# A change to a kernel

A Trainium2 kernel in raw Bass. Each change is traced through the code before it is run; then its result is given, and at the end why.

## The inputs

From the reference program:

~~~python
kernel_name = 'mk_adaln_attn_ffn_d1_seqx_r8_e28fe4'
~~~

The reference program's inputs, by name, type and shape:

~~~text
x: float32 [8, 128, 512]
itok_B_3_7: int32 [8]
itok_B_0_23: int32 [8]
L0_cond_weight: float32 [8, 512, 512]
L0_attn_wq: float32 [512, 512]
L0_attn_wk: float32 [128, 512]
L0_attn_wv: float32 [128, 512]
L0_attn_wo: float32 [512, 512]
L0_cond2_W: float32 [512, 512]
L0_cond2_b: float32 [512]
L0_cond2_lora_As: float32 [32, 512, 16]
L0_cond2_lora_Bs: float32 [32, 16, 512]
L0_ffn_gate_q: int32 [1376, 512]
L0_ffn_gate_scale: float32 [1376]
L0_ffn_gate_A: float32 [512, 32]
L0_ffn_gate_B: float32 [32, 1376]
L0_ffn_up_q: int32 [1376, 512]
L0_ffn_up_scale: float32 [1376]
L0_ffn_up_A: float32 [512, 32]
L0_ffn_up_B: float32 [32, 1376]
L0_ffn_down_q: int32 [512, 1376]
L0_ffn_down_scale: float32 [512]
L0_ffn_down_A: float32 [1376, 32]
L0_ffn_down_B: float32 [32, 512]
~~~

## The kernel

This version passes the check below. Parts that the changes do not touch are left out, as marked.

~~~python
from contextlib import ExitStack
import concourse.bass as bass
from concourse import mybir
ALU = mybir.AluOpType
ACT = mybir.ActivationFunctionType
AX_X = mybir.AxisListType.X
F32 = mybir.dt.float32
F32R = mybir.dt.float32r
BF16 = mybir.dt.bfloat16
I32 = mybir.dt.int32
P = 128
H = 512
KB = H // P
B, S = 8, 128
HALVES = 2
NB = B // HALVES
T = NB * S
NH, NKV, HD = 32, 8, 16
GROUPS = NH // NKV
PAIRS = NKV // 2
QK_SCALE = HD ** -0.5
ADAPTERS, SLOTS, R2 = 8, 32, 16
R = 32
I_TILES = 11
IP = I_TILES * P
PROJ = 6
Q_ZERO, Q_STEP, LR_SCALE, LORA_SCALE = 7.5, 0.005, 0.02, 2.0
D_CHUNKS = (I_TILES + 1) // 2
W_CHUNKS = I_TILES + D_CHUNKS
U_CHUNKS = W_CHUNKS - I_TILES % 2
PROJ_BANK = (4, 5, 6, 7, 0, 2)
ROT = 1 + GROUPS
S_BANK = (4, 5, 3)
ST_BANK = (6, 7)
LATE = D_CHUNKS - 3
ORDER = [x for s in range(8 * NB) for x in [("scores", s)] + ([("max", s // 8 - 1)] if s > 8 and s % 8 == 1 else [])]
ORDER.append(("max", NB - 1))
LEAD = 14
ON = NB - 1 + GROUPS
ST_ORDER = [0, 2, 4, 6, 1, 3, 5, 7]
MASKED = -1e30
REC = 0
EVACUATE_AT = 4
SHIFT_AT = 6
RECIPROCALS_AT = (25, 26, 27, 28, 32, 33, 34, 35)
VALUES_AT = (0, 2)
WARM = (8, 12, 12, 3, 2, 10)
def adaln_attn_ffn(nc, xT, ids, cond_w, proj_w, wo_w, c2_w, c2_b, c2_A, c2_B, gu_q, dn_q, scales,
                   gA, uA, gB, uB, dA, dB, rope_tab, causal, eye, key_rows, head_cols, out):
    with ExitStack() as ctx:
        def sb(name, shape, dt):
            return ctx.enter_context(nc.sbuf_tensor(name, shape, dt))
        def sem(name):
            return ctx.enter_context(nc.semaphore(name))
        bank = [ctx.enter_context(nc.psum_tensor(f"bank{k}", [P, T], F32)) for k in range(8)]
        projw = sb("projw", [P, 2, KB, PROJ * P], F32R)
        wow = sb("wow", [P, 2, KB, H], F32R)
        guA = sb("guA", [P, 2, KB, 4, R], F32R)
        guB = sb("guB", [P, 2, IP], F32R)
        dnA = sb("dnA", [P, I_TILES, 4, R], F32R)
        dnB = sb("dnB", [P, H], F32R)
        headsel = sb("headsel", [NH, NKV, P], F32R)
        rope = sb("rope", [P, 2, S], F32)
        maskq = sb("maskq", [P, NB * S], BF16)
        eyef = sb("eyef", [P, P], F32)
        eyeb = sb("eyeb", [P, P], BF16)
        keyrow = sb("keyrow", [P, 4], F32)
        headcol = sb("headcol", [NH, GROUPS], F32)
        headrow = sb("headrow", [NH, NKV], F32)
        ones2 = sb("ones2", [P, 2, 32], F32)
        scale = sb("scale", [P, 2 * I_TILES + KB], F32)
        bias2 = sb("bias2", [P, KB], F32)
        ids_sb = sb("ids_sb", [1, 2 * B], I32)
        xres = sb("xres", [P, KB, T], F32)
        with nc.sbuf_tensor("qlm0", [P, GROUPS, T], F32R) as qlm0:
            pass
        stage = sb("stage", [P, 4, 1024], F32)
        wf = sb("wf", [P, 2, 1024], F32R)
        vpad = sb("vpad", [P, NB, NKV, 32], F32)
        slots = sb("slots", [P, 8, T], F32)
        nrm = sb("nrm", [P, 2, T], F32)
        pv = sb("pv", [P, T], F32)
        khi = sb("khi", [P, 2, T], F32R)
        mx = sb("mx", [P, 2, NKV, GROUPS], F32)
        loraA = sb("loraA", [P, NB, KB, R2], F32)
        loraB = sb("loraB", [P, H], F32)
        lorah = sb("lorah", [P, T], F32)
        xc = sb("xc", [P, 2, KB, T], F32R)
        with nc.sbuf_tensor("rawp", [P, KB, PROJ * P], F32) as raw_proj:
            pass
        arena = sb("arena", [P, 3 * 4096], F32R)
        att = xc
        qhh = arena[:, 0:4096].rearrange("p (t j n) -> p t j n", t=2, j=GROUPS)
        x1 = arena[:, 0:4096].rearrange("p (a k n) -> p a k n", a=2, k=KB)
        khl = arena[:, 4096:8192].rearrange("p (g n) -> p g n", g=NKV)
        ksel = arena[:, 8192:12288].rearrange("p (g n) -> p g n", g=NKV)
# ... lines 97 to 109 left out
        U_SLOT = (2, 3, 6, 7)
        R_SLOT = (2, 4, 5, 6, 7)
        kdup = (slots[:, 3, :], nrm[:, 1, :])
        qlm = (qlm0[:, :, :], wf[:, :, :].rearrange("p a n -> p (a n)").rearrange("p (j n) -> p j n", j=GROUPS))
        def hid(n, part):
            if n < 4:
                return xcf[:, 1024 * n + 512 * part:1024 * n + 512 * part + 512]
            at = (1024 * (n - 4) if n < 8 else 8192 + 1024 * (n - 8)) + 512 * part
            return arena[:, at:at + 512]
        def f(ap):
            return ap.bitcast(F32)
        def wi(m):
            return (m + 2) % 4
        wi_uses = [len([m for m in range(W_CHUNKS) if wi(m) == s]) for s in range(4)]
        def wait_convert(eng, i, m):
            s = wi(m)
            eng.wait_ge(s_wi[s], 16 * (i * wi_uses[s] + m // 4 + 1))
            if 2 <= m < I_TILES + 2:
                eng.wait_ge(s_gu, i * I_TILES + m - 1)
            elif m >= I_TILES + 2:
                eng.wait_ge(s_dn, i * D_CHUNKS + m - I_TILES - 1)
        s_wi = [sem(f"s_wi{n}") for n in range(4)]
        s_gu = sem("s_gu")
        s_dn = sem("s_dn")
        s_wc = [sem(f"s_wc{n}") for n in range(NB)]
        s_x = [sem(f"s_xin{n}") for n in range(NB)]
        s_ids = sem("s_ids")
        s_rawp = [sem(f"s_rawp{n}") for n in range(KB)]
        s_condb = sem("s_condb")
        s_w2raw = sem("s_w2raw")
        s_raw = [sem(f"s_raw{n}") for n in range(4)]
        s_c2 = sem("s_c2")
        s_zeros = sem("s_zeros")
        s_la = sem("s_la")
        s_lb = sem("s_lb")
        s_reshi = sem("s_reshi")
        s_reslo = sem("s_reslo")
        s_w2lo = sem("s_w2lo")
        s_w2hi = sem("s_w2hi")
        s_wf = sem("s_wf")
        s_wfu = sem("s_wfu")
        s_hlo = sem("s_hlo")
        s_t = sem("s_t")
        s_y = sem("s_y")
        s_out = [sem(f"s_out{n}") for n in range(HALVES)]
        s_const = sem("s_const")
        s_projhi = sem("s_projhi")
        s_cond = sem("s_cond")
        s_xchi = sem("s_xchi")
        s_rope = sem("s_rope")
        s_kdup = [sem(f"s_kdup{n}") for n in range(2)]
        s_km = sem("s_km")
        s_sel = sem("s_sel")
        s_ksel = [sem(f"s_ksel{n}") for n in range(2)]
        s_ksin = sem("s_ksin")
        s_krope = sem("s_krope")
        s_projlo = sem("s_projlo")
        s_qhi = sem("s_qhi")
        s_proj = sem("s_proj")
        s_vT = sem("s_vT")
        s_on = sem("s_on")
        s_ahi = sem("s_ahi")
        s_ST = sem("s_ST")
        s_pused = sem("s_pused")
        s_exp = sem("s_exp")
        s_x1 = sem("s_x1")
        s_x1hi = sem("s_x1hi")
        s_xbhi = sem("s_xbhi")
        s_g = sem("s_g")
        s_th = sem("s_th")
        s_h = sem("s_h")
        s_hhi = sem("s_hhi")
        s_h1 = sem("s_h1")
        s_tgu = sem("s_tgu")
        s_sw = sem("s_sw")
        s_sin = sem("s_sin")
        s_cos = sem("s_cos")
        s_alo = sem("s_alo")
        s_p = sem("s_p")
        s_x1lo = sem("s_x1lo")
        s_init = sem("s_init")
        s_headrow = sem("s_headrow")
        s_xclo = sem("s_xclo")
        s_khi = sem("s_khi")
        s_klo = sem("s_klo")
        s_qlo = sem("s_qlo")
        s_S = sem("s_S")
        s_max = sem("s_max")
        s_mT = sem("s_mT")
        s_shift = sem("s_shift")
        s_shift2 = sem("s_shift2")
        s_pv = sem("s_pv")
        s_rec = sem("s_rec")
        s_vtr = sem("s_vtr")
        s_v = sem("s_v")
        s_wo = sem("s_wo")
        s_lh = sem("s_lh")
        s_lhs = sem("s_lhs")
        s_xblo = sem("s_xblo")
        s_zp = sem("s_zp")
        s_zhi = sem("s_zhi")
        s_z = sem("s_z")
        s_u = sem("s_u")
        s_dl = sem("s_dl")
        s_dno = sem("s_dno")
        block = ctx.enter_context(nc.Block())
        @block.sync
        def _(sp):
            def load_adapter(i, b):
                a = sp.value_load(ids_sb[0:1, i * NB + b:i * NB + b + 1], min_val=0, max_val=ADAPTERS - 1)
                sp.dma_start(adapter[b], cond_w[bass.ds(a, 1)].rearrange("a p n -> p (a n)")).then_inc(s_wc[b], 16)
            def load_x(i):
                for b in range(NB):
                    sp.dma_start(xres[:, :, S * b:S * b + S], xT[i, :, :, S * b:S * b + S]).then_inc(s_x[b], 16)
# ... lines 224 to 226 left out
            for i in range(HALVES):
# ... lines 228 to 249 left out
                def load_w2():
                    sp.wait_ge(s_ST, (i + 1) * 8 * NB)
                    sp.dma_start(stage_flat[:, 0:2048], c2_w).then_inc(s_w2raw, 16)
# ... lines 253 to 264 left out
                for m in range(W_CHUNKS):
# ... lines 266 to 271 left out
                    else:
                        sp.wait_ge(s_wf, i * W_CHUNKS + m - 3)
                        sp.wait_ge(s_wfu, i * U_CHUNKS + m - 3)
                    n = 512 if m == W_CHUNKS - 1 and I_TILES % 2 else 1024
                    src = gu_q[m] if m < I_TILES else dn_q[m - I_TILES, :, 0:n]
                    sp.dma_start(stage[:, s, 0:n].bitcast(I32), src).then_inc(s_wi[s], 16)
# ... lines 278 to 295 left out
        def _(act):
            for dst, src in ((rope[:, :, :], rope_tab), (maskq[:, :], causal), (eyef[:, :], eye),
                             (keyrow[:, :], key_rows), (headcol[:, :], head_cols), (scale[:, :], scales),
                             (bias2[:, :], c2_b)):
                act.dma_start(dst, src).then_inc(s_const, 16)
            def project_hi(k):
                act.wait_ge(s_rawp[k], 16)
                nc.scalar.activation(projw[:, 0, k, :], raw_proj[:, k, :], ACT.Copy).then_inc(s_projhi, 1)
            def resident_hi(r):
                act.wait_ge(s_raw[r], 16 if r == 0 else 32)
                if r == 0:
                    nc.scalar.activation(wow[:, 0, :, :], raw_wo, ACT.Copy).then_inc(s_reshi, 1)
                elif r == 1:
                    nc.scalar.activation(guB[:, 0, :], raw_B, ACT.Copy).then_inc(s_reshi, 1)
                    nc.scalar.activation(dnB[:, :], raw_dB, ACT.Copy).then_inc(s_reshi, 1)
                elif r == 2:
                    nc.scalar.activation(guB[:, 1, :], raw_B, ACT.Copy).then_inc(s_reshi, 1)
                    for c in (0, 1, 3):
                        nc.scalar.activation(dnA[:, :, c, :], raw_dA, ACT.Copy).then_inc(s_reshi, 1)
                else:
                    nc.scalar.activation(guA[:, :, :, :, :], raw_guA, ACT.Copy).then_inc(s_reshi, 1)
            for i in range(HALVES):
                if i == 0:
                    project_hi(0)
                for k in range(KB):
                    act.wait_ge(s_cond, i * KB + k + 1)
                    nc.scalar.activation(xc[:, 0, k, :], bank[k][:, :], ACT.Copy).then_inc(s_xchi, 1)
                if i == 0:
                    for k in range(1, KB):
                        project_hi(k)
                    act.wait_ge(s_const, 16 * 7)
                def k_hi(t):
                    act.wait_ge(s_kdup[t], 32 * (i + 1))
                    nc.scalar.activation(khi[64:128, t, :], kdup[t][64:128, :], ACT.Copy).then_inc(s_khi, 1)
                def k_masked(t):
                    act.wait_ge(s_klo, i * 2 + t + 1)
                    for g in range(4):
                        nc.scalar.activation(khl[:, 4 * t + g, :], kdup[t], ACT.Copy,
                                             scale=keyrow[:, g:g + 1]).then_inc(s_km, 1)
                def q_hi(j):
                    act.wait_ge(s_rope, i * GROUPS + j + 1)
                    if i == 0 and j == 0:
                        act.wait_ge(s_projlo, KB)
                    for t in range(2):
                        for r in (t, 1 - t):
                            nc.scalar.activation(qhh[64 * r:64 * r + 64, t, j, :], slots[64 * t:64 * t + 64, 4 + j, :],
                                                 ACT.Copy).then_inc(s_qhi, 1)
                k_hi(0)
                k_hi(1)
                k_masked(0)
                q_hi(0)
                k_masked(1)
                act.wait_ge(s_proj, i * PROJ + PROJ)
                nc.scalar.activation(nrm[:, 0, :], bank[PROJ_BANK[-1]][:, :], ACT.Copy).then_inc(s_vT, 1)
                for j in range(1, GROUPS):
                    q_hi(j)
                def copy_shift(b):
                    act.wait_ge(s_shift, i * NB + b + 1)
                    nc.scalar.activation(qlm[1][64:64 + NH, :, S * b:S * b + S],
                                         f(qlm[0][64:64 + NH, :, S * b:S * b + S]), ACT.Copy).then_inc(s_shift2, 1)
                def evacuate(b):
                    act.wait_ge(s_pused, i * 8 + 2 * b + 2)
                    if b:
                        act.wait_ge(s_on, i * ON + b)
                    nc.scalar.activation(pv[:, :], bank[0][:, :], ACT.Copy).then_inc(s_pv, 1)
                def attention_hi(b):
                    act.wait_ge(s_on, i * ON + b + 1)
                    nc.scalar.activation(att[:, 0, :, S * b:S * b + S],
                                         nrm[:, b % 2, :].rearrange("p (j n) -> p j n", j=GROUPS),
                                         ACT.Copy).then_inc(s_ahi, 1)
                copy_shift(0)
                for b in range(NB):
                    for n in range(NKV):
                        if b and n == EVACUATE_AT:
                            evacuate(b - 1)
                        act.wait_ge(s_ST, i * 32 + 8 * b + n + 1)
                        if b:
                            act.wait_ge(s_pused, i * 8 + 2 * b - (1 if n < 4 else 0))
                        nc.scalar.activation(slots[:, n, :], bank[ST_BANK[n % 2]][:, :], ACT.Exp,
                                             scale=QK_SCALE).then_inc(s_exp, 1)
                        if n == SHIFT_AT and b + 1 < NB:
                            copy_shift(b + 1)
                    if b:
                        attention_hi(b - 1)
                    if i == 0 and b < 3:
                        resident_hi(b)
                b = NB - 1
                for j in range(GROUPS):
                    act.wait_ge(s_on, i * ON + b + j + 1)
                    nc.scalar.activation(att[:, 0, j, S * b:S * b + S], nrm[:, b % 2, S * j:S * j + S],
                                         ACT.Copy).then_inc(s_ahi, 1)
                act.wait_ge(s_w2raw, i * 16 + 16)
                for k in range(KB):
                    nc.scalar.activation(w2[:, 0, k, :], raw_w2[:, k, :], ACT.Copy).then_inc(s_w2hi, 1)
                for k in range(KB):
                    act.wait_ge(s_x1, i * KB + k + 1)
                    nc.scalar.activation(x1[:, 0, k, :], xres[:, k, :], ACT.Copy).then_inc(s_x1hi, 1)
                if i == 0:
                    resident_hi(3)
                def convert(m):
                    if m == W_CHUNKS - 1 and I_TILES % 2:
                        return
                    wait_convert(act, i, m)
                    nc.scalar.activation(wf[:, m % 2, 512:1024], stage[:, wi(m), 512:1024].bitcast(I32), ACT.Copy,
                                         bias=-Q_ZERO).then_inc(s_wfu, 1)
                for k in range(KB):
                    act.wait_ge(s_c2, i * KB + k + 1)
                    nc.scalar.activation(xb[:, 0, k, :], bank[k][:, :], ACT.Identity,
                                         bias=bias2[:, k:k + 1]).then_inc(s_xbhi, 1)
                convert(0)
                convert(1)
                def tanh(n):
                    act.wait_ge(s_g, i * I_TILES + n + 1)
                    nc.scalar.activation(slots[:, 4 + n % 2, :], slots[:, n % 2, :], ACT.Tanh,
                                         scale=0.5).then_inc(s_th, 1)
                def hidden_hi(n):
                    act.wait_ge(s_h, i * I_TILES + n + 1)
                    nc.scalar.activation(hid(n, 0), slots[:, U_SLOT[n % 4], :], ACT.Copy).then_inc(s_hhi, 1)
                for n in range(I_TILES):
                    gate, up = bank[4 * (n % 2)], bank[4 * (n % 2) + 1]
                    convert(n + 2)
                    act.wait_ge(s_gu, i * I_TILES + n + 1)
                    if n >= 2:
                        act.wait_ge(s_h1, i * I_TILES + n - 1)
                    nc.scalar.activation(slots[:, n % 2, :], gate[:, :], ACT.Copy,
                                         scale=scale[:, n:n + 1]).then_inc(s_tgu, 1)
                    if n >= 4:
                        act.wait_ge(s_hlo, i * I_TILES + n - 3)
                    nc.scalar.activation(slots[:, U_SLOT[n % 4], :], up[:, :], ACT.Copy,
                                         scale=scale[:, I_TILES + n:I_TILES + n + 1]).then_inc(s_tgu, 1)
                    if n >= 1:
                        tanh(n - 1)
                    if n >= 2:
                        hidden_hi(n - 2)
                tanh(I_TILES - 1)
                hidden_hi(I_TILES - 2)
                hidden_hi(I_TILES - 1)
                for m in range(I_TILES + 2, W_CHUNKS):
                    convert(m)
        @block.gpsimd
        def _(pool):
            nc.gpsimd.memset(vpad[:, :, :, :], 0.0).then_inc(s_zeros, 1)
            nc.gpsimd.memset(ones2[:, :, :], 0.0).then_inc(s_zeros, 1)
            nc.gpsimd.memset(lorah[:, :], 0.0).then_inc(s_zeros, 1)
            nc.gpsimd.memset(loraB[:, :], 0.0).then_inc(s_zeros, 1)
            pool.wait_ge(s_zeros, 4)
            nc.gpsimd.memset(ones2[:, 0, 0:16], 1.0).then_inc(s_zeros, 1)
            nc.gpsimd.memset(ones2[:, 1, 16:32], 1.0).then_inc(s_zeros, 1)
            pool.wait_ge(s_const, 16 * 7)
            def resident_lo(r):
                sub = nc.gpsimd.tensor_tensor
                pool.wait_ge(s_reshi, (1, 3, 7, 8)[r])
                if r == 0:
                    sub(wow[:, 1, :, :], raw_wo, f(wow[:, 0, :, :]), ALU.subtract).then_inc(s_reslo, 1)
                elif r == 1:
                    pool.wait_ge(s_alo, 1)
                    sub(guB[96:128, 0, :], raw_B[96:128], f(guB[96:128, 0, :]), ALU.subtract).then_inc(s_reslo, 1)
                    sub(dnB[96:128, :], raw_dB[96:128], f(dnB[96:128, :]), ALU.subtract).then_inc(s_reslo, 1)
                    pool.wait_ge(s_reslo, 3)
                elif r == 2:
                    pool.wait_ge(s_alo, 2)
                    sub(guB[96:128, 1, :], raw_B[96:128], f(guB[96:128, 1, :]), ALU.subtract).then_inc(s_reslo, 1)
                    pool.wait_ge(s_reslo, 4)
                    sub(dnA[:, :, 2, :], raw_dA, f(dnA[:, :, 0, :]), ALU.subtract).then_inc(s_reslo, 1)
                else:
                    sub(guA[:, :, :, 2, :], raw_guA[:, :, :, 2, :], f(guA[:, :, :, 0, :]), ALU.subtract).then_inc(s_reslo, 1)
            for i in range(HALVES):
                def rotate(t):
                    x, sw = slots[:, R_SLOT[t], :], slots[:, t % 2, :]
                    pool.wait_ge(s_sw, i * ROT + t + 1)
                    sw3 = sw.rearrange("p (b n) -> p b n", b=NB)
                    sin = rope[:, 1:2, :].broadcast_to([P, NB, S])
                    nc.gpsimd.tensor_tensor(sw3, sw3, sin, ALU.mult).then_inc(s_sin, 1)
                    pool.wait_ge(s_sin, i * GROUPS + t)
                    pool.wait_ge(s_cos, i * ROT + t + 1)
                    nc.gpsimd.tensor_tensor(x, x, sw, ALU.add).then_inc(s_rope, 1)
                pool.wait_ge(s_init, 3)
                if i:
                    pool.wait_ge(s_dno, i * KB)
                for b in range(NB):
                    pool.dma_start(ksel[64:64 + NH, :, S * b:S * b + S], headsel[:, :, :]).then_inc(s_sel, 16)
                for t in range(1, ROT):
                    rotate(t)
                for t in range(2):
                    pool.wait_ge(s_km, i * 8 + 4 * t + 4)
                    pool.dma_start(ksel[0:64, 4 * t:4 * t + 4, :], khl[0:64, 4 * t:4 * t + 4, :]).then_inc(s_ksel[t], 16)
                def normalise(b):
                    pool.wait_ge(s_pv, i * (NB - 1) + b + 1)
                    pool.wait_ge(s_rec, i * 16 + 4 * b + 4)
                    nc.gpsimd.tensor_tensor(nrm[:, b % 2, :], pv[:, :], nrm[:, b % 2, :], ALU.mult).then_inc(s_on, 1)
                def attention_lo(b):
                    pool.wait_ge(s_ahi, i * ON + b + 1)
                    nc.gpsimd.tensor_tensor(att[:, 1, :, S * b:S * b + S],
                                            nrm[:, b % 2, :].rearrange("p (j n) -> p j n", j=GROUPS),
                                            f(att[:, 0, :, S * b:S * b + S]), ALU.subtract).then_inc(s_alo, 1)
                for b in range(NB):
                    for n in range(NKV):
                        if b and n == EVACUATE_AT + 1:
                            normalise(b - 1)
                        pool.wait_ge(s_exp, i * 32 + 8 * b + n + 1)
                        p = slots[:, n, :].rearrange("p (j q) -> p j q", j=GROUPS)
                        nc.gpsimd.affine_select(out=p, in_=p, compare_op=ALU.is_ge, fill=0.0, base=0,
                                                pattern=[[0, GROUPS], [1, S]],
                                                channel_multiplier=-1).then_inc(s_p, 1)
                    if b:
                        attention_lo(b - 1)
                    if i == 0 and b < 3:
                        resident_lo(b)
                b = NB - 1
                for j in range(GROUPS):
                    pool.wait_ge(s_ahi, i * ON + b + j + 1)
                    nc.gpsimd.tensor_tensor(att[:, 1, j, S * b:S * b + S], nrm[:, b % 2, S * j:S * j + S],
                                            f(att[:, 0, j, S * b:S * b + S]), ALU.subtract).then_inc(s_alo, 1)
                for k in range(KB):
                    pool.wait_ge(s_w2hi, i * KB + k + 1)
                    nc.gpsimd.tensor_tensor(w2[:, 1, k, :], raw_w2[:, k, :], f(w2[:, 0, k, :]),
                                            ALU.subtract).then_inc(s_w2lo, 1)
                for k in range(KB):
                    pool.wait_ge(s_x1hi, i * KB + k + 1)
                    nc.gpsimd.tensor_tensor(x1[:, 1, k, :], xres[:, k, :], f(x1[:, 0, k, :]),
                                            ALU.subtract).then_inc(s_x1lo, 1)
                if i == 0:
                    resident_lo(3)
                for n in range(I_TILES):
                    pool.wait_ge(s_hhi, i * I_TILES + n + 1)
                    nc.gpsimd.tensor_tensor(hid(n, 1), slots[:, U_SLOT[n % 4], :], f(hid(n, 0)),
                                            ALU.subtract).then_inc(s_hlo, 1)
        @block.vector
        def _(dve):
            dve.wait_ge(s_const, 16 * 7)
            nc.vector.tensor_scalar(scale[:, :], scale[:, :], Q_STEP, None, ALU.mult).then_inc(s_init, 1)
            nc.vector.tensor_copy(eyeb[:, :], eyef[:, :]).then_inc(s_init, 1)
            nc.vector.tensor_reduce(headrow[:, :], eyef[0:NH, 0:NH].rearrange("h (g j) -> h g j", j=GROUPS),
                                    AX_X, ALU.max).then_inc(s_headrow, 1)
            dve.wait_ge(s_headrow, 1)
            nc.vector.tensor_copy(headsel[:, :, :], headrow[:, :].rearrange("h (g o) -> h g o", o=1)
                                  .broadcast_to([NH, NKV, P])).then_inc(s_init, 1)
            def project_lo(k):
                dve.wait_ge(s_projhi, k + 1)
                nc.vector.tensor_tensor(projw[:, 1, k, :], raw_proj[:, k, :], f(projw[:, 0, k, :]),
                                        ALU.subtract).then_inc(s_projlo, 1)
            for i in range(HALVES):
                if i == 0:
                    project_lo(0)
                for k in range(KB):
                    dve.wait_ge(s_xchi, i * KB + k + 1)
                    nc.vector.tensor_tensor(xc[:, 1, k, :], bank[k][:, :], f(xc[:, 0, k, :]),
                                            ALU.subtract).then_inc(s_xclo, 1)
                if i == 0:
                    for k in range(1, KB):
                        project_lo(k)
                def rotate(t):
                    ps = bank[PROJ_BANK[t]]
                    dve.wait_ge(s_proj, i * PROJ + t + 1)
                    if t == 2:
                        dve.wait_ge(s_krope, i + 1)
                    if t >= 3:
                        dve.wait_ge(s_rope, i * GROUPS + t - 2)
                    nc.vector.stream_shuffle(slots[:, t % 2, :], ps[:, :],
                                             [16 * (p // 16) + (p + 8) % 16 for p in range(32)]).then_inc(s_sw, 1)
                    cos = rope[:, 0:1, :].broadcast_to([P, NB, S])
                    nc.vector.tensor_tensor(slots[:, R_SLOT[t], :].rearrange("p (b n) -> p b n", b=NB),
                                            ps[:, :].rearrange("p (b n) -> p b n", b=NB), cos,
                                            ALU.mult).then_inc(s_cos, 1)
                def rotate_k():
                    x, sw = slots[:, R_SLOT[0], :], slots[:, 0, :]
                    sw3 = sw.rearrange("p (b n) -> p b n", b=NB)
                    dve.wait_ge(s_sw, i * ROT + 1)
                    nc.vector.tensor_tensor(sw3, sw3, rope[:, 1:2, :].broadcast_to([P, NB, S]),
                                            ALU.mult).then_inc(s_ksin, 1)
                    dve.wait_ge(s_ksin, i + 1)
                    dve.wait_ge(s_cos, i * ROT + 1)
                    nc.vector.tensor_tensor(x, x, sw, ALU.add).then_inc(s_krope, 1)
                def k_lo(t):
                    dve.wait_ge(s_khi, i * 2 + t + 1)
                    nc.vector.tensor_tensor(kdup[t][64:128, :], kdup[t][64:128, :], f(khi[64:128, t, :]),
                                            ALU.subtract).then_inc(s_klo, 1)
                def q_lo(j):
                    dve.wait_ge(s_qhi, i * 16 + 4 * j + 3)
                    for t in range(2):
                        nc.vector.tensor_tensor(qlm[t][0:64, j, :], slots[64 * t:64 * t + 64, 4 + j, :],
                                                f(qhh[64 * t:64 * t + 64, t, j, :]), ALU.subtract).then_inc(s_qlo, 1)
                def maxima(s):
                    b, j, t = s // 8, s % 8 // 2, s % 2
                    at = S_BANK[ORDER.index(("scores", s)) % 3]
                    dve.wait_ge(s_S, i * 32 + s + 1)
                    nc.vector.tensor_reduce(mx[:, b % 2, 4 * t:4 * t + 4, j],
                                            bank[at][:, :].rearrange("p (g k) -> p g k", g=4),
                                            AX_X, ALU.max).then_inc(s_max, 1)
                def store_shift(b):
                    dve.wait_ge(s_mT, i * NB + b + 1)
                    at = S_BANK[ORDER.index(("max", b)) % 3]
                    mt = bank[at][0:NH, 0:S].rearrange("h (o q) -> h o q", o=1).broadcast_to([NH, GROUPS, S])
                    sel = headcol[:, :].rearrange("h (j o) -> h j o", o=1).broadcast_to([NH, GROUPS, S])
                    nc.vector.tensor_tensor(qlm[0][64:64 + NH, :, S * b:S * b + S], mt, sel,
                                            ALU.mult).then_inc(s_shift, 1)
                def reciprocal(b, j):
                    if j == 0:
                        dve.wait_ge(s_pused, i * 8 + 2 * b + 2)
                        if b >= 2:
                            dve.wait_ge(s_alo, i * ON + b - 1)
                    nc.vector.reciprocal(nrm[:, b % 2, S * j:S * j + S], bank[1 + b % 2][:, S * j:S * j + S]).then_inc(s_rec, 1)
                rotate(0)
                rotate_k()
                rotate(1)
                rotate(2)
                k_lo(0)
                k_lo(1)
                rotate(3)
                rotate(4)
                def read(n):
                    kind, at = ORDER[n]
                    (maxima if kind == "scores" else store_shift)(at)
                q_lo(0)
                read(0)
                read(1)
                q_lo(1)
                read(2)
                read(3)
                q_lo(2)
                for n in range(4, 8):
                    read(n)
                q_lo(3)
                for n in range(8, 11):
                    read(n)
                dve.wait_ge(s_vtr, i + 1)
                vt = bank[1][:, :].rearrange("p (b m c d) -> p b m c d", b=NB, m=PAIRS, c=2)
                vp = vpad[:, :, :, :].rearrange("p b (m c) n -> p b m c n", c=2)
                for c in range(2):
                    nc.vector.tensor_copy(vp[:, :, :, c, 16 * c:16 * c + 16], vt[:, :, :, c, :]).then_inc(s_v, 1)
                todo = [(b, j) for b in range(NB - 1) for j in range(GROUPS)]
                for n in range(11, len(ORDER)):
                    read(n)
                    if n in RECIPROCALS_AT:
                        reciprocal(*todo.pop(0))
                for b, j in todo:
                    reciprocal(b, j)
                b = NB - 1
                for j in range(GROUPS):
                    reciprocal(b, j)
                    dve.wait_ge(s_rec, i * 16 + 4 * b + j + 1)
                    nc.vector.tensor_tensor(nrm[:, b % 2, S * j:S * j + S], bank[0][:, S * j:S * j + S],
                                            nrm[:, b % 2, S * j:S * j + S], ALU.mult).then_inc(s_on, 1)
                for k in range(KB):
                    dve.wait_ge(s_wo, i * KB + k + 1)
                    nc.vector.tensor_tensor(xres[:, k, :], bank[4 + k][:, :], xres[:, k, :],
                                            ALU.add).then_inc(s_x1, 1)
                for b in range(NB):
                    dve.wait_ge(s_lh, i * NB + b + 1)
                    nc.vector.tensor_scalar(lorah[32 * b:32 * b + R2, S * b:S * b + S],
                                            bank[4][32 * b:32 * b + R2, 0:S], LORA_SCALE, None,
                                            ALU.mult).then_inc(s_lhs, 1)
                for k in range(KB):
                    dve.wait_ge(s_xbhi, i * KB + k + 1)
                    nc.vector.scalar_tensor_tensor(out=xb[:, 1, k, :], in0=bank[k][:, :], scalar=bias2[:, k:k + 1],
                                                   in1=f(xb[:, 0, k, :]), op0=ALU.add,
                                                   op1=ALU.subtract).then_inc(s_xblo, 1)
                def low_rank(k, w, ps):
                    dve.wait_ge(s_zp, i * 3 + k + 1)
                    nc.vector.tensor_copy(z[:, w, :], ps[:, :]).then_inc(s_zhi, 1)
                    dve.wait_ge(s_zhi, i * 3 + k + 1)
                    nc.vector.tensor_tensor(z[R:2 * R, w, :], ps[R:2 * R, :], f(z[R:2 * R, w, :]),
                                            ALU.subtract).then_inc(s_z, 1)
                def convert(m):
                    wait_convert(dve, i, m)
                    nc.vector.tensor_scalar(wf[:, m % 2, 0:512], stage[:, wi(m), 0:512].bitcast(I32), -Q_ZERO, None,
                                            ALU.add).then_inc(s_wf, 1)
                def hidden(n):
                    g, u, th = slots[:, n % 2, :], slots[:, U_SLOT[n % 4], :], slots[:, 4 + n % 2, :]
                    dve.wait_ge(s_th, i * I_TILES + n + 1)
                    nc.vector.scalar_tensor_tensor(out=th, in0=th, scalar=1.0, in1=g, op0=ALU.add,
                                                   op1=ALU.mult).then_inc(s_h1, 1)
                    dve.wait_ge(s_h1, i * I_TILES + n + 1)
                    dve.wait_ge(s_u, i * I_TILES + n + 1)
                    nc.vector.scalar_tensor_tensor(out=u, in0=th, scalar=0.5, in1=u, op0=ALU.mult,
                                                   op1=ALU.mult).then_inc(s_h, 1)
                convert(0)
                convert(1)
                low_rank(0, 0, bank[5])
                low_rank(1, 1, bank[6])
                for n in range(I_TILES):
                    gl, ul = bank[4 * (n % 2) + 2], bank[4 * (n % 2) + 3]
                    g, u = slots[:, n % 2, :], slots[:, U_SLOT[n % 4], :]
                    convert(n + 2)
                    dve.wait_ge(s_tgu, i * 2 * I_TILES + 2 * n + 1)
                    nc.vector.scalar_tensor_tensor(out=g, in0=gl[:, :], scalar=LR_SCALE, in1=g, op0=ALU.mult,
                                                   op1=ALU.add).then_inc(s_g, 1)
                    dve.wait_ge(s_tgu, i * 2 * I_TILES + 2 * n + 2)
                    nc.vector.scalar_tensor_tensor(out=u, in0=ul[:, :], scalar=LR_SCALE, in1=u, op0=ALU.mult,
                                                   op1=ALU.add).then_inc(s_u, 1)
                    if n:
                        hidden(n - 1)
                hidden(I_TILES - 1)
                for m in range(I_TILES + 2, LATE + I_TILES + 1):
                    convert(m)
# ... lines 691 to 693 left out
                for k in range(KB):
                    dve.wait_ge(s_dl, i * KB + k + 1)
                    nc.vector.scalar_tensor_tensor(out=slots[:, k, :], in0=bank[k][:, :], scalar=LR_SCALE,
                                                   in1=xres[:, k, :], op0=ALU.mult, op1=ALU.add).then_inc(s_t, 1)
                for k in range(KB):
                    dve.wait_ge(s_t, i * KB + k + 1)
                    dve.wait_ge(s_dno, i * KB + k + 1)
                    nc.vector.scalar_tensor_tensor(out=slots[:, k, :], in0=bank[4 + k][:, :],
                                                   scalar=scale[:, 2 * I_TILES + k:2 * I_TILES + k + 1],
                                                   in1=slots[:, k, :], op0=ALU.mult, op1=ALU.add).then_inc(s_y, 1)
        @block.tensor
        def _(pe):
            mm = nc.tensor.matmul
            def split3(ps, whi, wlo, xhi, xlo, start, stop):
                mm(ps, whi, xhi, start=start, stop=False)
                mm(ps, whi, xlo, start=False, stop=False)
                return mm(ps, wlo, xhi, start=False, stop=stop)
            def keep_warm(n, k):
                for _ in range(n):
                    mm(bank[k][:, :], eyeb[:, :], maskq[:, :], start=True, stop=True)
            pe.wait_ge(s_init, 3)
            keep_warm(WARM[0], 0)
            for i in range(HALVES):
# ... lines 717 to 731 left out
                def project(t, k):
                    last = split3(bank[PROJ_BANK[t]][:, :], projw[:, 0, k, P * t:P * t + P],
                                  projw[:, 1, k, P * t:P * t + P], xc[:, 0, k, :], xc[:, 1, k, :],
                                  k == 0, k == KB - 1)
                    if k == KB - 1:
                        last.then_inc(s_proj, 1)
# ... lines 738 to 745 left out
                def bank_read(n):
                    if n >= 3:
                        kind, at = ORDER[n - 3]
                        if kind == "scores":
                            pe.wait_ge(s_max, i * 32 + at + 1)
                        else:
                            pe.wait_ge(s_shift, i * NB + at + 1)
                    elif n == 0:
                        pe.wait_ge(s_cos, i * ROT + 2)
                def scores(s):
                    b, j, t = s // 8, s % 8 // 2, s % 2
                    n = ORDER.index(("scores", s))
                    ps = bank[S_BANK[n % 3]]
                    if b == 0:
                        pe.wait_ge(s_km, i * 8 + 4 * t + 4)
                        pe.wait_ge(s_qhi, i * 16 + 4 * j + 2 * t + 2)
                    bank_read(n)
                    mm(ps[:, :], eyeb[:, :], maskq[:, :], start=True, stop=False)
                    mm(ps[:, :], qhh[:, t, j, S * b:S * b + S], khl[:, 4 * t:4 * t + 4, S * b:S * b + S],
                       start=False, stop=True).then_inc(s_S, 1)
                def turn_max(b):
                    n = ORDER.index(("max", b))
                    bank_read(n)
                    pe.wait_ge(s_max, i * 32 + 8 * b + 8)
                    nc.tensor.transpose(bank[S_BANK[n % 3]][0:NH, 0:S],
                                        mx[:, b % 2, :, :].rearrange("p g j -> p (g j)"),
                                        eyef[:, :]).then_inc(s_mT, 1)
                def scores_turned(s):
# ... lines 774 to 779 left out
                    if s % 8 == 0:
                        pe.wait_ge(s_shift, i * NB + b + 1)
                    if g // 4 and ST_ORDER.index(4) == s % 8:
                        pe.wait_ge(s_shift2, i * NB + b + 1)
                    if s >= 2:
# ... lines 785 to 789 left out
                def values(b, c):
                    if b == 0:
                        pe.wait_ge(s_v, i * 2 + 2)
                    if c == 0 and b:
                        pe.wait_ge(s_pv, i * (NB - 1) + b)
                    if c == 0 and b > 1:
                        pe.wait_ge(s_rec, i * 16 + 4 * b - 4)
                    pe.wait_ge(s_p, i * 32 + 8 * b + 4 * c + 4)
                    for m in range(PAIRS):
                        mm(bank[0][32 * m:32 * m + 32, :], vpad[:, b, 2 * m + c, :], slots[:, 4 * c + m, :],
# ... lines 800 to 814 left out
                for b in range(NB):
                    last = nc.tensor.transpose(bank[1][:, S * b:S * b + S], nrm[:, 0, S * b:S * b + S], eyef[:, :])
                last.then_inc(s_vtr, 1)
                scores(6)
                scores(7)
                keep_warm(WARM[4], 0)
                def issue(n):
                    kind, at = ORDER[n]
                    (scores if kind == "scores" else turn_max)(at)
# ... lines 824 to 826 left out
                for s in range(8 * NB):
# ... lines 828 to 832 left out
                    for c in range(2):
                        if b and n == VALUES_AT[c]:
                            values(b - 1, c)
                for c in range(2):
                    values(NB - 1, c)
                keep_warm(WARM[5], 3)
                if i == 0:
                    pe.wait_ge(s_reslo, 1)
                for j in range(GROUPS):
                    pe.wait_ge(s_alo, i * ON + NB + j)
                    for o in range(KB):
                        last = split3(bank[4 + o][:, :], wow[:, 0, j, P * o:P * o + P], wow[:, 1, j, P * o:P * o + P],
                                      att[:, 0, j, :], att[:, 1, j, :], j == 0, j == GROUPS - 1)
                        if j == GROUPS - 1:
                            last.then_inc(s_wo, 1)
                for k in range(KB):
# ... lines 849 to 919 left out
def kernel(**inputs):
# ... lines 921 to 925 left out
    def blocks(w):
        return w.reshape(-1, P, w.shape[1]).transpose(1, 0, 2).reshape(P, -1)
    def pad(w, axis):
        n = IP - w.shape[axis]
        return np.pad(w, [(0, n if d == axis else 0) for d in range(w.ndim)])
# ... lines 931 to 933 left out
    arrays["cond_w"] = a["L0_cond_weight"].transpose(0, 2, 1).reshape(ADAPTERS, KB, P, H).transpose(
        0, 2, 1, 3).reshape(ADAPTERS, P, KB * H)
    wq = a["L0_attn_wq"].reshape(NKV, GROUPS, HD, H)
    rows = [a["L0_attn_wk"]]
    rows += [wq[:, j].reshape(P, H) for j in range(GROUPS)] + [a["L0_attn_wv"]]
    arrays["proj_w"] = blocks(np.concatenate(rows).T)
    wo = a["L0_attn_wo"].T.reshape(NKV, GROUPS, HD, H).transpose(1, 0, 2, 3).reshape(H, H)
    arrays["wo_w"] = blocks(wo)
    arrays["c2_w"] = blocks(a["L0_cond2_W"].T)
# ... lines 943 to 953 left out
    arrays["gA"] = blocks(np.tile(a["L0_ffn_gate_A"], (1, 4)))
    arrays["uA"] = blocks(np.tile(a["L0_ffn_up_A"], (1, 4)))
    arrays["gB"] = np.tile(pad(a["L0_ffn_gate_B"], 1), (4, 1))
    arrays["uB"] = np.tile(pad(a["L0_ffn_up_B"], 1), (4, 1))
    arrays["dA"] = blocks(pad(a["L0_ffn_down_A"], 0))
    arrays["dB"] = np.tile(a["L0_ffn_down_B"], (4, 1))
# ... lines 960 to 962 left out
    arrays["rope_tab"] = np.tile(np.stack([np.cos(angle), np.sin(angle) * sign], 1), (P // HD, 1, 1)).astype(np.float32)
    q, k = np.arange(S)[:, None], np.arange(S)[None, :]
    arrays["causal"] = np.tile(np.where(k <= q, 0.0, MASKED), (1, NB)).astype(ml_dtypes.bfloat16)
    arrays["eye"] = np.eye(P, dtype=np.float32)
    arrays["key_rows"] = (np.arange(P)[:, None] % 64 // HD == np.arange(4)).astype(np.float32)
    arrays["head_cols"] = -(np.arange(NH)[:, None] % GROUPS == np.arange(GROUPS)).astype(np.float32)
    nc = bacc.Bacc("TRN2", target_bir_lowering=False, num_devices=1)
    aps, ins = {}, {}
    for name, v in arrays.items():
        v = np.ascontiguousarray(v)
        ins[f"in_{name}_dram"] = v
        aps[name] = nc.dram_tensor(f"in_{name}_dram", v.shape, mybir.dt.from_np(v.dtype), kind="ExternalInput").ap()
    out = nc.dram_tensor("out_0_dram", (HALVES, P, KB, T), F32, kind="ExternalOutput").ap()
# ... lines 976 to 980 left out
~~~

## The check

Each version is built for the chip and then run in the instruction-level simulator with its race detector on. The run must end, and the outputs must be finite and agree with the reference within bounds. A version can fail by a data race, a semaphore race, a deadlock, NaN or inf, wrong values, a read of memory that it has not written, or a refusal by the build. The simulator fills memory that was never written with NaN and refuses most reads of bytes that still belong to an earlier tile. The race detector takes semaphore waits and drains, with what follows from them, as order. Queue order serves between TensorE's matmuls and transposes, except in the row-tile case below; on another engine it does not order a compute instruction's write after an earlier compute instruction's read, whatever the distance. It also counts as data races, when nothing orders them, two engines on one PSUM bank and 32-partition quadrant, reads included; two matmuls from different row tiles of one tiling mode into one bank and quadrant; and two Pool instructions in which different Q7 cores both read or both write the same 16 partitions, the cores being counted from each operand's start partition. A wait on an engine's compute instruction covers its earlier compute instructions. Most reads of SBUF or PSUM bytes last written under another tensor's name are refused, padding included.

## Change 1, to the kernel above

~~~diff
--- before.py
+++ after.py
@@ -41,6 +41,8 @@
 MASKED = -1e30
 REC = 0
 EVACUATE_AT = 4
+NORMALISE_AT = 1
+SPLIT_AT = 2
 SHIFT_AT = 6
 RECIPROCALS_AT = (25, 26, 27, 28, 32, 33, 34, 35)
 VALUES_AT = (0, 2)
@@ -168,6 +170,7 @@
         s_proj = sem("s_proj")
         s_vT = sem("s_vT")
         s_on = sem("s_on")
+        s_onlast = sem("s_onlast")
         s_ahi = sem("s_ahi")
         s_ST = sem("s_ST")
         s_pused = sem("s_pused")
@@ -356,10 +359,10 @@
                 def evacuate(b):
                     act.wait_ge(s_pused, i * 8 + 2 * b + 2)
                     if b:
-                        act.wait_ge(s_on, i * ON + b)
+                        act.wait_ge(s_on, i * (NB - 1) + b)
                     nc.scalar.activation(pv[:, :], bank[0][:, :], ACT.Copy).then_inc(s_pv, 1)
                 def attention_hi(b):
-                    act.wait_ge(s_on, i * ON + b + 1)
+                    act.wait_ge(s_on, i * (NB - 1) + b + 1)
                     nc.scalar.activation(att[:, 0, :, S * b:S * b + S],
                                          nrm[:, b % 2, :].rearrange("p (j n) -> p j n", j=GROUPS),
                                          ACT.Copy).then_inc(s_ahi, 1)
@@ -368,6 +371,8 @@
                     for n in range(NKV):
                         if b and n == EVACUATE_AT:
                             evacuate(b - 1)
+                        if b > 1 and n == SPLIT_AT:
+                            attention_hi(b - 2)
                         act.wait_ge(s_ST, i * 32 + 8 * b + n + 1)
                         if b:
                             act.wait_ge(s_pused, i * 8 + 2 * b - (1 if n < 4 else 0))
@@ -375,13 +380,12 @@
                                              scale=QK_SCALE).then_inc(s_exp, 1)
                         if n == SHIFT_AT and b + 1 < NB:
                             copy_shift(b + 1)
-                    if b:
-                        attention_hi(b - 1)
                     if i == 0 and b < 3:
                         resident_hi(b)
+                attention_hi(NB - 2)
                 b = NB - 1
                 for j in range(GROUPS):
-                    act.wait_ge(s_on, i * ON + b + j + 1)
+                    act.wait_ge(s_onlast, i * GROUPS + j + 1)
                     nc.scalar.activation(att[:, 0, j, S * b:S * b + S], nrm[:, b % 2, S * j:S * j + S],
                                          ACT.Copy).then_inc(s_ahi, 1)
                 act.wait_ge(s_w2raw, i * 16 + 16)
@@ -448,12 +452,12 @@
                 if r == 0:
                     sub(wow[:, 1, :, :], raw_wo, f(wow[:, 0, :, :]), ALU.subtract).then_inc(s_reslo, 1)
                 elif r == 1:
-                    pool.wait_ge(s_alo, 1)
+                    pool.wait_ge(s_p, 16)
                     sub(guB[96:128, 0, :], raw_B[96:128], f(guB[96:128, 0, :]), ALU.subtract).then_inc(s_reslo, 1)
                     sub(dnB[96:128, :], raw_dB[96:128], f(dnB[96:128, :]), ALU.subtract).then_inc(s_reslo, 1)
                     pool.wait_ge(s_reslo, 3)
                 elif r == 2:
-                    pool.wait_ge(s_alo, 2)
+                    pool.wait_ge(s_p, 24)
                     sub(guB[96:128, 1, :], raw_B[96:128], f(guB[96:128, 1, :]), ALU.subtract).then_inc(s_reslo, 1)
                     pool.wait_ge(s_reslo, 4)
                     sub(dnA[:, :, 2, :], raw_dA, f(dnA[:, :, 0, :]), ALU.subtract).then_inc(s_reslo, 1)
@@ -490,17 +494,19 @@
                                             f(att[:, 0, :, S * b:S * b + S]), ALU.subtract).then_inc(s_alo, 1)
                 for b in range(NB):
                     for n in range(NKV):
-                        if b and n == EVACUATE_AT + 1:
-                            normalise(b - 1)
+                        if b > 1 and n == NORMALISE_AT:
+                            normalise(b - 2)
+                        if b > 1 and n == SPLIT_AT + 1:
+                            attention_lo(b - 2)
                         pool.wait_ge(s_exp, i * 32 + 8 * b + n + 1)
                         p = slots[:, n, :].rearrange("p (j q) -> p j q", j=GROUPS)
                         nc.gpsimd.affine_select(out=p, in_=p, compare_op=ALU.is_ge, fill=0.0, base=0,
                                                 pattern=[[0, GROUPS], [1, S]],
                                                 channel_multiplier=-1).then_inc(s_p, 1)
-                    if b:
-                        attention_lo(b - 1)
                     if i == 0 and b < 3:
                         resident_lo(b)
+                normalise(NB - 2)
+                attention_lo(NB - 2)
                 b = NB - 1
                 for j in range(GROUPS):
                     pool.wait_ge(s_ahi, i * ON + b + j + 1)
@@ -635,7 +641,7 @@
                     reciprocal(b, j)
                     dve.wait_ge(s_rec, i * 16 + 4 * b + j + 1)
                     nc.vector.tensor_tensor(nrm[:, b % 2, S * j:S * j + S], bank[0][:, S * j:S * j + S],
-                                            nrm[:, b % 2, S * j:S * j + S], ALU.mult).then_inc(s_on, 1)
+                                            nrm[:, b % 2, S * j:S * j + S], ALU.mult).then_inc(s_onlast, 1)
                 for k in range(KB):
                     dve.wait_ge(s_wo, i * KB + k + 1)
                     nc.vector.tensor_tensor(xres[:, k, :], bank[4 + k][:, :], xres[:, k, :],
~~~

### Trace

1. The diff, hunk by hunk.
   - Constants: `NORMALISE_AT = 1`, `SPLIT_AT = 2`.
   - A new semaphore `s_onlast`.
   - ACT `evacuate` and `attention_hi`: the `s_on` base becomes `i * (NB - 1)`. They touch bank 0, `pv`, `nrm` and `att[:, 0]`.
   - ACT batch loop: `attention_hi(b - 2)` at n = 2 for b > 1. The call at the batch end goes, `attention_hi(NB - 2)` follows the loop, and the last batch waits `s_onlast`.
   - Pool `resident_lo`: waits `s_alo` 1 and 2 become `s_p` 16 and 24, before writes of `guB[96:128]` and `dnB[96:128]`.
   - Pool batch loop: `normalise(b - 2)` at n = 1, `attention_lo(b - 2)` at n = 3, and both for NB - 2 after the loop.
   - DVE: the last batch's product increments `s_onlast`.

2. Semaphore totals. `s_on` now has Pool as its only visible producer, with `normalise` of 0, 1, 2, so 3 per half. In half 1, `evacuate(1)` waits 3 + 1 = 4 and `attention_hi(2)` waits 6, and six increments exist. `s_onlast` gets 4 per half from DVE, and ACT waits `i * GROUPS + j + 1`, which is 1..4 then 5..8. `s_ahi` and `s_alo` still get 3 + 4 = 7 = `ON` per half, so `reciprocal`'s `i * ON + b - 1` and PE's `i * ON + NB + j` keep their base. With two producers on one `s_on`, Pool's late `normalise(2)` and DVE's first product could have satisfied each other's wait. The split removes that.

3. `pv` with the later normalise: can `evacuate(b)` overwrite a value not yet consumed? `evacuate(0)` runs in batch 1 at n = 4. `evacuate(1)` in batch 2 at n = 4 waits `s_on` >= 1, which is `normalise(0)` in Pool batch 2 at n = 1. `evacuate(2)` in batch 3 waits `s_on` >= 2, `normalise(1)`. In half 1, `evacuate(0)` has no such wait, but ACT has passed `attention_hi(2)` of half 0, whose wait was `s_on` >= 3, the last read of `pv`. Both the read and the older write are ordered.

4. Is there a cycle in batch 2? ACT stops before exp(2,2) on `s_on` >= 1. Pool needs exp(2,0) (`s_exp` >= 17), `s_pv` >= 1 and `s_rec` >= 4. Exp(2,0) needs `s_pused` >= 3, thus `values(1, 0)`, which needs `s_pv` >= 1 and `s_p` >= 12, all from batch 1. DVE's batch 0 reciprocals follow reads 25 to 28. `ORDER` is scores 0..9, max 0 at index 10, scores 10..17 at 11..18, max 1 at 19, scores 18..25 at 20..27, max 2 at 28. The lead code of PE is partly left out, but with `LEAD = 14` index 28 belongs near turned step 14. The earlier version demanded `s_rec` >= 4 before Pool's select (1,5), whereas this one demands it after (2,0), with ACT's gating wait also later. Pool then reaches n = 3 and waits `s_ahi` >= 1, which ACT gives before exp(2,2). Pool has passed selects (2,1) and (2,2) by then, and exp(2,2) comes after that ACT copy, so neither waits on the other.

5. Batch 3. `values(2, 0)` needs `s_pv` >= 2 (step 3, met in batch 2), `s_rec` >= 4 and `s_p` >= 20. The twentieth select is (2,3), after `attention_lo(0)`, which step 4 releases. Exp(3,0) needs `s_pused` >= 5, then Pool's `normalise(1)` needs `s_rec` >= 8. Those reciprocals follow reads 32..35. The first waits `s_pused` >= 4, `values(1, 1)` in PE's batch 2, and read 35 waits for the transpose of max 3, near turned step 21. None needs an exp of batch 3 beyond (3,0). ACT's `attention_hi(1)` and `evacuate(2)` then pass, and `values(3, 0)` gets `s_pv` >= 3.

6. After the loops. ACT waits `s_on` >= 3. Pool's `normalise(2)` waits `s_pv` >= 3 and `s_rec` >= 12. DVE's `reciprocal(2, 0)` waits `s_pused` >= 6 and `s_alo` >= 1, both available from batch 3 and batch 2. Pool's `attention_lo(2)` waits `s_ahi` >= 3. DVE's `reciprocal(3, 0)` waits `s_pused` >= 8 and `s_alo` >= 2, which `attention_lo(1)` gave in batch 3 at n = 3. The chain drains.

7. `nrm` reuse. Slot 0 holds batches 0 and 2. `reciprocal(2)` may write only after `s_alo` >= 1, which follows `attention_lo(0)`, itself after `s_ahi` >= 1, so both readers are done. Slot 1: `reciprocal(3)` after `s_alo` >= 2 likewise. While Pool works on slot 0 for batch 2, DVE writes slot 1, so the overlap is disjoint. Half 1 rewrites slot 0 by ACT after `s_proj`. PE reached those projections only after output-projection matmuls that waited `s_alo` >= 4, hence after `attention_lo(2)`.

8. Pool read after Pool write: the Trainium skill's "GPSIMD Engine Reference" says consecutive Pool instructions are no barrier between cores. `attention_lo(b)` reads `nrm` after waiting `s_ahi` >= b + 1, and ACT gave that only after `s_on` >= b + 1, the write's own completion. Selects placed between touch `slots`, not `nrm`, `pv` or `att`.

9. The Q7 core rule for `[96:128]`. Operands there count from core 0, while full-height Pool operands use cores 6 and 7. Before `resident_lo(1)` the last Pool instruction is now select (1,7), number 16, and `s_p` >= 16 covers it and all earlier ones. Before `resident_lo(2)` the last is select (2,7), number 24, which also covers `normalise(0)` and `attention_lo(0)`. Should `s_alo` have stayed? At the end of batch 1 it would be 0, so that old wait would hang. The following full-height work waits `s_reslo` >= 3 and >= 4, still in place.

10. `att` completeness. PE's j = 0 wait is `s_alo` >= 4, the three batch splits plus j = 0. Pool issues `attention_lo(2)` third, and `s_ahi` order on ACT matches: 0, 1, 2, then four pieces. All columns 0..383 are written before the first matmul, and column block 384..511 piece by piece.

11. Banks. `values(b)` rewrites bank 0 after `s_pv` and bank 1 + b % 2 after `s_rec` >= 4b - 4. `evacuate` is still the only ACT reader of bank 0 here, and DVE's final products read it after `s_pused` >= 8, which follows `s_pv` >= 3. ACT and DVE never meet on bank 0.

12. Left-out lines: the raw-load waits of SP (228 to 249), parts of `scores_turned`, `values` and the PE loop are unseen, so whether one uses `s_on` or `s_alo` cannot be read. The moved operands keep their engines and memories, so no new legality question appears. SBUF does not grow.

13. Weighing. Every count rebased on `s_on`, `s_onlast` and `s_p` matches its producers, and no cycle appears in the printed lines. The riskiest new access is ACT's `evacuate(1)` write of `pv` close behind Pool's delayed `normalise(0)`; `act.wait_ge(s_on, i * (NB - 1) + b)` closes it. The forecast is a pass, with the remaining doubt on the unseen SP and PE waits.

Verdict before the run: it passes the check (chance of passing: 88 in 100).

### Result

The version passed the check.

## Why change 1 passed

A near version failed with a semaphore race:

~~~text
SemaphoreRace: DVE (I-1618) increments semaphore 157:s_on from 3 to 4 and is not ordered after Activation (I-634)'s wait for it >= 3, which can be met by Pool (I-1254) (incremented it to 3) and also by this update: on hardware the wait may pass after either.
~~~

From that version to this one:

~~~diff
--- before.py
+++ after.py
@@ -171,4 +171,5 @@
         s_vT = sem("s_vT")
         s_on = sem("s_on")
+        s_onlast = sem("s_onlast")
         s_ahi = sem("s_ahi")
         s_ST = sem("s_ST")
@@ -359,8 +360,8 @@
                     act.wait_ge(s_pused, i * 8 + 2 * b + 2)
                     if b:
-                        act.wait_ge(s_on, i * ON + b)
+                        act.wait_ge(s_on, i * (NB - 1) + b)
                     nc.scalar.activation(pv[:, :], bank[0][:, :], ACT.Copy).then_inc(s_pv, 1)
                 def attention_hi(b):
-                    act.wait_ge(s_on, i * ON + b + 1)
+                    act.wait_ge(s_on, i * (NB - 1) + b + 1)
                     nc.scalar.activation(att[:, 0, :, S * b:S * b + S],
                                          nrm[:, b % 2, :].rearrange("p (j n) -> p j n", j=GROUPS),
@@ -385,5 +386,5 @@
                 b = NB - 1
                 for j in range(GROUPS):
-                    act.wait_ge(s_on, i * ON + b + j + 1)
+                    act.wait_ge(s_onlast, i * GROUPS + j + 1)
                     nc.scalar.activation(att[:, 0, j, S * b:S * b + S], nrm[:, b % 2, S * j:S * j + S],
                                          ACT.Copy).then_inc(s_ahi, 1)
@@ -641,5 +642,5 @@
                     dve.wait_ge(s_rec, i * 16 + 4 * b + j + 1)
                     nc.vector.tensor_tensor(nrm[:, b % 2, S * j:S * j + S], bank[0][:, S * j:S * j + S],
-                                            nrm[:, b % 2, S * j:S * j + S], ALU.mult).then_inc(s_on, 1)
+                                            nrm[:, b % 2, S * j:S * j + S], ALU.mult).then_inc(s_onlast, 1)
                 for k in range(KB):
                     dve.wait_ge(s_wo, i * KB + k + 1)
~~~

The riskiest place is the count on `s_on`. This change moves `normalise(NB - 2)` behind the Pool batch loop. DVE's last-batch product waits only on its own `s_rec` and, through `reciprocal(3, 0)`, on `s_pused` >= 8 and `s_alo` >= 2. None of these requires `normalise(2)`. If both engines incremented `s_on`, DVE's first product could supply the third count, and ACT's `attention_hi(2)` could read `nrm[:, 0, :]` before Pool had multiplied it.

The near version's message shows this. ACT waits for `s_on` >= 3, Pool raised it to 3, and DVE's increment from 3 to 4 is not ordered after that wait. The wait is likely the one in `attention_hi(NB - 2)` of half 0. The rule comes from the message, and the check text lists a semaphore race as a failure: a wait that increments of two engines can meet, with the later increment ordered neither after the wait nor after the increments that the wait counts, is a race.

The line that keeps it right is DVE's `.then_inc(s_onlast, 1)`, matched by `act.wait_ge(s_onlast, i * GROUPS + j + 1)`. Pool alone then feeds `s_on`, three per half, so the base becomes `i * (NB - 1)`.

In the starting kernel one shared `s_on` was safe. `normalise(2)` stood before select (3,5), and `values(3, 1)` needs `s_p` >= 32, so `s_pused` >= 8 put Pool's third increment before DVE's first.

On a chip. No chip run of this version is shown, and a pass in the simulator leaves that open.

The trace in hindsight. The forecast was right. Step 2 decided it: it counts three `s_on` increments per half, four on `s_onlast`, and names the clash of Pool's late `normalise(2)` with DVE's first product, which the near run confirms. Step 6 lists the waits of `reciprocal(3, 0)` but does not say that they leave `normalise(2)` unordered. Step 13 ranks the `pv` write highest, though the near run shows the count on `s_on` was the place that broke.



Steps 4 and 5 place reads 28 and 35 "near turned step 14" and "near turned step 21", a guess over left-out PE lines. The pass settles, for the simulator, that no deadlock arises there and that the unseen SP and PE lines of step 12 do no harm.

To carry over. When one producer's increment is moved later on a semaphore that a second engine also increments, check whether the second engine's increments are still ordered after it, or after the wait that counts it. If neither, a wait meant for the first can be met by the second; giving each producer its own semaphore with its waits rebased, as here, removes that.
